# A change to a kernel

A Trainium2 kernel in raw Bass. Each change is traced through the code before it is run; then its result is given, and at the end why.

## The inputs

From the reference program:

~~~python
kernel_name = 'mk_seq_preln_d1_jaxref_r4_b5dd26'
_drawn_inputs = setup_inputs
def setup_inputs(seed: int=0):
    np.random.seed(seed)
    _w = jnp.asarray
    def _L0_attn_setup():
        import jax, jax.numpy as jnp
        import numpy as np
        B_SZ, L, D, N = (2, 512, 256, 16)
        key = jax.random.key(seed)
        ks = jax.random.split(key, 8)
        x = jax.random.normal(ks[0], (B_SZ, L, D), dtype=jnp.float32)
        s1 = 1.0 / np.sqrt(D)
        W1 = jax.random.uniform(ks[1], (D, D), minval=-s1, maxval=s1, dtype=jnp.float32)
        b1 = jax.random.uniform(ks[2], (D,), minval=-s1, maxval=s1, dtype=jnp.float32)
        W2 = jax.random.uniform(ks[3], (N, D), minval=-s1, maxval=s1, dtype=jnp.float32)
        b2 = jax.random.uniform(ks[4], (N,), minval=-s1, maxval=s1, dtype=jnp.float32)
        W3 = jax.random.uniform(ks[5], (N, D), minval=-s1, maxval=s1, dtype=jnp.float32)
        b3 = jax.random.uniform(ks[6], (N,), minval=-s1, maxval=s1, dtype=jnp.float32)
        lim = np.sqrt(6.0 / (D + N))
        A = jax.random.uniform(ks[7], (D, N), minval=-lim, maxval=lim, dtype=jnp.float32)
        return {'x': x, 'W1': W1, 'b1': b1, 'W2': W2, 'b2': b2, 'W3': W3, 'b3': b3, 'A': A}
    _L0_attn_in = _L0_attn_setup()
    def _L0_ffn_setup():
        import jax, jax.numpy as jnp
        import numpy as np
        TOP_K = 2
        key = jax.random.key(seed)
        k1, k2, k3, k4, k5 = jax.random.split(key, 5)
        B, S, D, F, E = (2, 256, 256, 512, 8)
        return {'x': jax.random.normal(k1, (B, S, D), dtype=jnp.float32), 'router_kernel_DE': jax.random.normal(k2, (D, E), dtype=jnp.float32) * 0.02, 'kernel_gating_EDF': jax.random.normal(k3, (E, D, F), dtype=jnp.float32) * 0.02, 'kernel_up_EDF': jax.random.normal(k4, (E, D, F), dtype=jnp.float32) * 0.02, 'kernel_down_EFD': jax.random.normal(k5, (E, F, D), dtype=jnp.float32) * 0.02}
    _L0_ffn_in = _L0_ffn_setup()
    _d = {'L0_attn_x': _L0_attn_in['x'], 'L0_attn_W1': _L0_attn_in['W1'], 'L0_attn_b1': _L0_attn_in['b1'], 'L0_attn_W2': _L0_attn_in['W2'], 'L0_attn_b2': _L0_attn_in['b2'], 'L0_attn_W3': _L0_attn_in['W3'], 'L0_attn_b3': _L0_attn_in['b3'], 'L0_attn_A': _L0_attn_in['A'], 'L0_ffn_router_kernel_DE': _L0_ffn_in['router_kernel_DE'], 'L0_ffn_kernel_gating_EDF': _L0_ffn_in['kernel_gating_EDF'], 'L0_ffn_kernel_up_EDF': _L0_ffn_in['kernel_up_EDF'], 'L0_ffn_kernel_down_EFD': _L0_ffn_in['kernel_down_EFD']}
    _x0 = _d['L0_attn_x']
    _d['L0_attn_x'] = jax.random.normal(jax.random.fold_in(jax.random.key(seed), 1), (8, 1024, 256), dtype=_x0.dtype)
    del _x0
    return _d
def setup_inputs(seed=0):
    import zlib
    import numpy as np
    out = dict(_drawn_inputs(seed))
    spreads = {}
    factors = {'L0_attn_b1': 2.943,
     'L0_ffn_router_kernel_DE': 5.341,
     'L0_ffn_kernel_gating_EDF': 4.648,
     'L0_ffn_kernel_up_EDF': 4.603,
     'L0_ffn_kernel_down_EFD': 4.607}
    for name, (base, spread) in spreads.items():
        noise = np.random.default_rng([zlib.crc32(name.encode()), seed]).standard_normal(out[name].shape)
        drawn = base * np.exp(spread * noise) if base else spread * noise
        out[name] = jnp.asarray(drawn.astype(out[name].dtype))
    for name, factor in factors.items():
        out[name] = (out[name] * factor).astype(out[name].dtype)
    return out
~~~

## The kernel

This version passes the check below. Parts that the changes do not touch are left out, as marked.

~~~python
import concourse.bass as bass
from concourse import mybir
from contextlib import ExitStack
P = 128
D = 256
DC = D // P
TOKENS = 8 * 1024
COLS = TOKENS // P
G = 4
GROUPS = COLS // G
N = 16
NZ = D + 2 * N
E = 8
F = 512
FC = F // P
EXPERT = 2 * DC * F + FC * D
QUARTERS = 4
Q = EXPERT // QUARTERS
TOP_K = 2
EPS = 1e-5
REGION = TOKENS + P
ID = D
WT = D + 1
ROW = D + 1 + E
TILES = -(-(TOP_K * TOKENS // P + E - 1) // 4) * 4
DUMMY = E * REGION
DUMP = TOKENS
EARLY = 6
LOOP_FROM, LOOP_TO = 3, GROUPS - 1
SLOTS = GROUPS + 2
LINKS = 35
def moe_program(nc, x_in, wz_in, bz_in, router_in, experts_in, out):
    f32, f32r, bf16 = mybir.dt.float32, mybir.dt.float32r, mybir.dt.bfloat16
    i32, u32 = mybir.dt.int32, mybir.dt.uint32
    ALU = mybir.AluOpType
    ACT = mybir.ActivationFunctionType
    X = mybir.AxisListType.X
    sorted_rows = nc.dram_tensor("sorted_rows", (DUMMY + P, ROW), f32, kind="Internal").ap()
# ... lines 39 to 41 left out
    def place(name, shape, dt):
        size = 1
        for s in shape[1:]:
            size *= s
        size *= 2 if dt == bf16 else 4
        t = nc.alloc_sbuf_tensor_at(name, shape, dt, offset=at[0])
        at[0] += -(-size // 32) * 32
        return t
# ... lines 50 to 60 left out
    rows = place("rows", [P, 2, G, ROW], f32)
    xt2 = place("xt2", [P, G // 2, DC, P], f32)
# ... lines 63 to 73 left out
    base = place("base", [P, E], f32)
    stats_x = place("stats_x", [P, G, 6], f32)
    stats_x2 = place("stats_x2", [P, G, 6], f32)
    mv1 = place("mv1", [P, G, 2], f32)
    mv2 = place("mv2", [P, G, 2], f32)
# ... lines 79 to 81 left out
    y2 = place("y2", [P, G], f32)
# ... lines 83 to 91 left out
    pos = place("pos", [P, 2, TOP_K, G], u32)
# ... lines 93 to 109 left out
    with ctx:
        def sem(name):
            return ctx.enter_context(nc.semaphore(name))
        z = ctx.enter_context(nc.psum_tensor("z", [P, G, 512], f32))
        psum = [z[:, i] for i in range(G)] + [
            ctx.enter_context(nc.psum_tensor(f"bank{i}", [P, 512], f32))[:] for i in range(G, 8)]
# ... lines 116 to 122 left out
        x_loaded = [sem(f"x_loaded{i}") for i in range(4)]
# ... lines 124 to 127 left out
        norm2 = sem("norm2")
# ... lines 129 to 131 left out
        lo1 = sem("lo1")
# ... lines 133 to 138 left out
        rs2 = sem("rs2")
        xn2 = sem("xn2")
        t2_done = sem("t2_done")
        xt2_done = sem("xt2_done")
        logits = sem("logits")
        shifted = sem("shifted")
        exps = sem("exps")
        gap = sem("gap")
        gap_exp = sem("gap_exp")
        chose = sem("chose")
        ranks = sem("ranks")
        placed = sem("placed")
        ids_in = sem("ids_in")
        scattered = [sem(f"scattered{i}") for i in range(2)]
        stage_in = [sem(f"stage_in{i}") for i in range(2)]
# ... lines 154 to 164 left out
        class Own:
            def __init__(self, eng, semaphore):
                self.eng, self.sem, self.base, self.n = eng, semaphore, 0, 0
            def mark(self, instruction):
                instruction.then_inc(self.sem, 1)
                self.n += 1
                return self.base + self.n
            def wait(self, count=None):
                self.eng.wait_ge(self.sem, self.base + self.n if count is None else count)
        def run_slots(eng, slot, own=None, per_slot=0):
            for g in range(-1, LOOP_FROM):
                slot(g, g % 4, g // 4, g)
            if own:
                start = own.base + own.n
            with eng.Fori(0, (LOOP_TO - LOOP_FROM) // 4) as j:
                if own:
                    own.base, own.n = start + j * (4 * per_slot), 0
                for u in range(LOOP_FROM, LOOP_FROM + 4):
                    slot(4 * j + u, u % 4, j + u // 4, u, j)
                if own:
                    assert own.n == 4 * per_slot, own.n
            if own:
                own.base, own.n = start + per_slot * (LOOP_TO - LOOP_FROM), 0
            for g in range(LOOP_TO, SLOTS):
                slot(g, g % 4, g // 4, g)
        def parts(u, j):
            return (u + 1 < GROUPS, 0 <= u < GROUPS, 1 <= u <= GROUPS, 2 <= u, j is not None)
        def need(eng, semaphore, value):
            if not isinstance(value, int) or value > 0:
                eng.wait_ge(semaphore, value)
        def wait_apart(eng, semaphore, value):
            eng.wait_ge(semaphore, value)
            eng.sem_inc(passed[eng], 1)
        def before(b, r, n):
            return (b - n) % 4, r - (1 if b < n else 0)
        def quarter(u, j, i):
            k = 2 * (u - LOOP_FROM) + i
            return 2 * j + k // QUARTERS, k % QUARTERS
        with nc.Block() as block:
            @block.sync
            def _(eng):
                def load_x(g, b):
                    eng.dma_start(x[:, b], x_cols[:, bass.ds(g * G, G), :]).then_inc(x_loaded[b], 16)
                def store_x2(g, b):
                    eng.wait_ge(x2_done, g + 1)
                    eng.dma_start(out_cols[:, bass.ds(g * G, G), :], x[:, b]).then_inc(x2_stored[b], 16)
                load_x(0, 0)
                eng.dma_start(wz_raw, wz_in).then_inc(wz_loaded, 16)
                eng.dma_start(bz_raw, bz_in).then_inc(wz_loaded, 16)
                eng.dma_start(router[:], router_in).then_inc(wz_loaded, 16)
                load_x(1, 1)
                load_x(2, 2)
                eng.wait_ge(wz_lo, 4)
                eng.dma_start(bz[1:2, :].bitcast(f32), bz_low).then_inc(bz_in_place, 16)
                load_x(3, 3)
                with eng.Fori(0, GROUPS // 4 - 1) as j:
                    for u in range(4):
                        g = 4 * j + 4 + u
                        store_x2(4 * j + u, u)
                        eng.wait_ge(xn2, 4 * G * j + G * (u + 1))
                        eng.wait_ge(x2_stored[u], 16 * (j + 1))
                        eng.wait_ge(wz_loaded, 48)
                        load_x(g, u)
                        for i in range(2):
                            k = 8 * j + 2 * u + i
                            eng.wait_ge(w_lo, k + 1)
                            eng.dma_start(stage[:, i], experts_in[bass.ds(k, 1), :, :]
                                          .rearrange("a p n -> p (a n)")).then_inc(stage_in[i], 16)
                for b in range(4):
                    store_x2(GROUPS - 4 + b, b)
                for b in range(4):
                    eng.wait_ge(x2_stored[b], GROUPS // 4 * 16)
# ... lines 237 to 274 left out
                def add_y(g, b):
                    eng.wait_ge(y_done, g + 1)
                    eng.tensor_tensor(x[:, b], x[:, b], sp[:], ALU.add).then_inc(x2_done, 1)
# ... lines 278 to 298 left out
            def _(eng):
                own = Own(eng, act_own)
                nc.scalar.preload_act_table_set("natural_log_exp_and_others")
                eng.wait_ge(wz_loaded, 48)
                nc.scalar.activation(wz[:, 0].rearrange("p c n -> p (c n)"), wz_raw, ACT.Copy).then_inc(wz_hi, 1)
                nc.scalar.activation(bz[0:1, :], bz_raw, ACT.Copy).then_inc(wz_hi, 1)
                eng.wait_ge(wz_lo, 4)
                eng.wait_ge(bz_in_place, 16)
                def slot(g, b, r, u, j=None):
                    enters, first, second, third, weights = parts(u, j)
                    b1, r1 = before(b, r, 1)
                    if first:
                        need(eng, z_done, g)
                        for half in range(2):
                            eng.wait_ge(t1_done, 2 * g + half + 1)
                            nc.scalar.activation(xt_hi[:, 2 * half:2 * half + 2].rearrange("p a c n -> p (a c n)"),
                                                 psum[4 + half], ACT.Copy).then_inc(hi1, 1)
                    if third:
                        eng.wait_ge(shifted, g - 1)
                        nc.scalar.activation(g32[:, 1], g32[:, 0], ACT.Exp).then_inc(exps, 1)
                    if weights:
                        for i in range(2):
                            e, q = quarter(u, j, i)
                            eng.wait_ge(stage_in[i], (g - LOOP_FROM + 1) * 16)
                            nc.scalar.activation(wall[:, bass.ds(2 * e, 1), q * Q:(q + 1) * Q]
                                                 .rearrange("p a n -> p (a n)"), stage[:, i], ACT.Copy).then_inc(w_hi, 1)
                    if second:
                        eng.wait_ge(stats2, g)
                        own.mark(nc.scalar.activation(ln2[:], mv2[:, :, 1], ACT.Ln, bias=EPS))
                        own.wait()
                        nc.scalar.activation(y2[:], ln2[:], ACT.Exp, scale=-0.5).then_inc(rs2, 1)
                    if enters:
                        eng.wait_ge(stats1, g + 2)
# ... lines 332 to 337 left out
                    if second:
                        eng.wait_ge(norm2, g)
                        if u >= 3:
                            b3, r3 = before(b, r, 3)
# ... lines 342 to 351 left out
                        own.mark(nc.scalar.activation(sp[:], sp[:], ACT.Exp, scale=-1.0))
                        own.wait()
                        nc.scalar.activation(sp[:], sp[:], ACT.Ln, bias=1.0).then_inc(soft, 1)
                    if enters:
                        eng.wait_ge(norm1, g + 2)
                        for c in range(G):
                            nc.scalar.activation(xn[:, (u + 1) % 2, c], x[:, (b + 1) % 4, c], ACT.Identity,
                                                 bias=shift[:, 0, c:c + 1], scale=rstd[:, 0, c:c + 1]).then_inc(xn1, 1)
                    if second:
                        for half in range(2):
                            eng.wait_ge(t2_done, 2 * g - 1 + half)
                            need(eng, logits, 2 * (g - 1) + half)
                            nc.scalar.activation(xt2[:].rearrange("p a c n -> p (a c n)"),
                                                 psum[6], ACT.Copy).then_inc(xt2_done, 1)
                run_slots(eng, slot, own, 4)
            @block.vector
            def _(eng):
                own = Own(eng, dve_own)
                V = nc.vector
# ... lines 371 to 373 left out
                V.tensor_copy(ones_row[:], stage[0:2, 0, 0:P]).then_inc(wz_lo, 1)
                V.tensor_copy(base[:], region[:]).then_inc(dve_own, 1)
                own.n = 1
                eng.wait_ge(wz_hi, 2)
                V.tensor_tensor(bz_low, bz_raw, bz[0:1, :].bitcast(f32), ALU.subtract).then_inc(wz_lo, 1)
                V.tensor_tensor(wz[:, 1].rearrange("p c n -> p (c n)"), wz_raw,
                                wz[:, 0].rearrange("p c n -> p (c n)").bitcast(f32), ALU.subtract).then_inc(wz_lo, 1)
                def bcast(a):
                    return a.unsqueeze(2).to_broadcast([P, G, E])
                order = prio[:].unsqueeze(1).to_broadcast([P, G, E])
# ... lines 384 to 388 left out
                def mark(instruction):
                    return own.mark(instruction)
                def rsqrt_1(mv, y0):
                    return mark(V.tensor_tensor(nw[:, 0], y0[:], y0[:], ALU.mult))
                def rsqrt_2(mv, y0):
                    return mark(V.scalar_tensor_tensor(nw[:, 1], mv[:, :, 1], EPS, nw[:, 0], ALU.add, ALU.mult))
                def rsqrt_3(mv, y0):
                    return mark(V.tensor_scalar(nw[:, 2], nw[:, 1], -0.5, 1.5, ALU.mult, ALU.add))
                def rsqrt_4(mv, y0, n):
                    return mark(V.tensor_tensor(rstd[:, n], y0[:], nw[:, 2], ALU.mult))
                def mean_shift(mv, n):
                    return V.scalar_tensor_tensor(shift[:, n], mv[:, :, 0], -1.0, rstd[:, n], ALU.mult, ALU.mult)
                def slot(g, b, r, u, j=None):
# ... lines 402 to 404 left out
                    if u == -1:
                        bn, rn = 0, 0
                    def weight(i):
                        e, q = quarter(u, j, i)
                        eng.wait_ge(w_hi, 2 * (g - LOOP_FROM) + i + 1)
                        V.tensor_tensor(
                            wall[:, bass.ds(2 * e + 1, 1), q * Q:(q + 1) * Q].rearrange("p a n -> p (a n)"),
                            stage[:, i],
                            wall[:, bass.ds(2 * e, 1), q * Q:(q + 1) * Q].rearrange("p a n -> p (a n)")
                            .bitcast(f32), ALU.subtract).then_inc(w_lo, 1)
                    if third:
                        eng.wait_ge(logits, 2 * (g - 1))
                        route = mark(V.tensor_reduce(mx, lg, X, ALU.max))
                    if first:
                        for half in range(2):
                            eng.wait_ge(hi1, 2 * g + half + 1)
                            V.tensor_tensor(xt_lo[:, 2 * half:2 * half + 2].rearrange("p a c n -> p (a c n)"),
                                            psum[4 + half],
                                            xt_hi[:, 2 * half:2 * half + 2].rearrange("p a c n -> p (a c n)")
                                            .bitcast(f32), ALU.subtract).then_inc(lo1, 1)
                    if third:
                        own.wait(route)
                        V.tensor_tensor(lsh, lg, bcast(mx), ALU.subtract).then_inc(shifted, 1)
                    if second:
                        eng.wait_ge(x2_done, g)
                        for c in range(G):
                            last = V.bn_stats(stats_x2[:, c], x[:, b1, c])
                        measured2 = mark(last)
                    if third:
                        eng.wait_ge(exps, g - 1)
                        route = mark(V.tensor_reduce(tmp4, ex, X, ALU.add))
                    if second:
                        wait_apart(eng, own.sem, measured2)
                        for c in range(G):
                            last = V.bn_aggr(mv2[:, c], stats_x2[:, c])
                        last.then_inc(stats2, 1)
                    if third:
                        own.wait(route)
                        route = mark(V.reciprocal(rec, tmp4))
                    if enters:
                        eng.wait_ge(x_loaded[bn], (rn + 1) * 16)
                        V.bn_stats(stats_x[:, 0], x[:, bn, 0])
                    if third:
                        own.wait(route)
                        route = mark(V.tensor_tensor(pr, ex, bcast(rec), ALU.mult))
                    if enters:
                        V.bn_stats(stats_x[:, 1], x[:, bn, 1])
                    if third:
                        own.wait(route)
                        route = mark(V.tensor_reduce(m1, pr, X, ALU.max))
                    if enters:
                        V.bn_stats(stats_x[:, 2], x[:, bn, 2])
                    if third:
                        own.wait(route)
                        route = mark(V.tensor_tensor(t32, pr, bcast(m1), ALU.is_equal))
                    if enters:
                        measured = mark(V.bn_stats(stats_x[:, 3], x[:, bn, 3]))
                    if third:
                        own.wait(route)
                        route = mark(V.tensor_tensor(t32, t32, order, ALU.mult))
                    if enters:
                        wait_apart(eng, own.sem, measured)
                        for c in range(G):
                            last = V.bn_aggr(mv1[:, c], stats_x[:, c])
                        last.then_inc(stats1, 1)
                    if third:
                        own.wait(route)
                        route = mark(V.tensor_reduce(best1, t32, X, ALU.max))
                    if second:
                        eng.wait_ge(rs2, g)
                        newton = rsqrt_1(mv2, y2)
                    if third:
                        own.wait(route)
                        route = mark(V.tensor_tensor(oh1, t32, bcast(best1), ALU.is_equal))
                    if second:
                        own.wait(newton)
                        newton = rsqrt_2(mv2, y2)
                    if third:
                        own.wait(route)
                        route = mark(V.scalar_tensor_tensor(pr, oh1, -2.0, pr, ALU.mult, ALU.add))
                    if second:
                        own.wait(newton)
                        newton = rsqrt_3(mv2, y2)
                    if third:
                        own.wait(route)
                        route = mark(V.tensor_reduce(tmp4, pr, X, ALU.max))
                    if second:
                        own.wait(newton)
                        newton = rsqrt_4(mv2, y2, 1)
                    if third:
                        own.wait(route)
                        V.tensor_tensor(dlt, tmp4, m1, ALU.subtract).then_inc(gap, 1)
                        route = mark(V.tensor_tensor(t32, pr, bcast(tmp4), ALU.is_equal))
                    if second:
                        own.wait(newton)
                        mean_shift(mv2, 1).then_inc(norm2, 1)
                    if weights:
                        weight(0)
                    if third:
                        own.wait(route)
                        route = mark(V.tensor_tensor(t32, t32, order, ALU.mult))
# ... lines 506 to 511 left out
                    if enters:
                        own.wait(newton)
                        newton = rsqrt_2(mv1, y1)
                    if third:
                        own.wait(route)
                        route = mark(V.tensor_tensor(oh2, t32, bcast(best2), ALU.is_equal))
                    if enters:
                        own.wait(newton)
                        newton = rsqrt_3(mv1, y1)
                    if third:
                        own.wait(route)
                        V.tensor_tensor(chosen[:], oh1, oh2, ALU.add).then_inc(chose, 1)
                    if enters:
                        own.wait(newton)
                        newton = rsqrt_4(mv1, y1, 0)
                    if third:
                        eng.wait_ge(gap_exp, g - 1)
                        route = mark(V.tensor_scalar(tmp4, edl, 1.0, None, ALU.add))
                    if enters:
                        own.wait(newton)
                        mean_shift(mv1, 0).then_inc(norm1, 1)
                    if third:
                        own.wait(route)
                        route = mark(V.reciprocal(w1, tmp4))
                    if weights:
                        weight(1)
                    if third:
                        own.wait(route)
                        both = mark(V.tensor_tensor(w2, edl, w1, ALU.mult))
                        V.tensor_tensor(t32, oh1, bcast(w1), ALU.mult)
                    if third:
                        own.wait(both)
                        both = mark(V.tensor_tensor(pr, oh2, bcast(w2), ALU.mult))
                        eng.wait_ge(ranks, g - 1)
                        route = mark(V.tensor_tensor(u32_, rank, base[:].unsqueeze(1).to_broadcast([P, G, E]), ALU.add))
                        own.wait(both)
                        both = mark(V.tensor_tensor(rows[:, u % 2, :, WT:WT + E], t32, pr, ALU.add))
                    if first:
                        eng.wait_ge(soft, g + 1)
                        summed = mark(V.tensor_tensor(bc[:], z_view[:, :, D:D + N], cc[:], ALU.mult))
                    if third:
                        own.wait(both)
                        own.wait(route)
                        both = mark(V.tensor_tensor(t32, oh1, u32_, ALU.mult))
                        route = mark(V.tensor_tensor(pr, oh2, u32_, ALU.mult))
                    if first:
                        V.scalar_tensor_tensor(sp[:], z_view[:, :, 0:D], 0.0, sp[:], ALU.max, ALU.add)\
# ... lines 559 to 561 left out
                    if third:
                        own.wait(route)
                        with nc.allow_low_precision(reason="row numbers, exact in float32"):
                            V.tensor_reduce(pos[:, u % 2, 0], t32, X, ALU.add)
                            V.tensor_reduce(pos[:, u % 2, 1], pr, X, ALU.add)
                        V.tensor_tensor(base[:], base[:], total, ALU.add).then_inc(placed, 1)
                    if first:
                        own.wait(summed)
                        eng.wait_ge(z_free, g + 1)
                        for c in range(G):
                            last = V.scalar_tensor_tensor(sp[:, c], xn[:, u % 2, c], s_bc[:, c:c + 1],
                                                          sp[:, c], ALU.mult, ALU.mult)
                        last.then_inc(y_done, 1)
                eng.sem_inc(w_lo, 2)
                run_slots(eng, slot, own, LINKS)
                eng.wait_ge(placed, GROUPS)
                own.mark(V.tensor_scalar(pads[:], base[:], pidx[:], None, ALU.add))
                own.wait()
                eng.sem_inc(pad_at, 1)
                for i in range(4):
                    eng.wait_ge(x2_stored[i], GROUPS // 4 * 16)
                kf = tile_no
                ge = flat[:, 256:256 + TILES * E].rearrange("p (k e) -> p k e", e=E)
# ... lines 585 to 615 left out
            def _(eng):
                T = nc.tensor
# ... lines 618 to 623 left out
                def slot(g, b, r, u, j=None):
                    enters, first, second, third, weights = parts(u, j)
                    def first_transposes():
                        for half in range(2):
                            eng.wait_ge(xn1, (g + 1) * G + 2 * half + 2)
                            if u >= 0:
                                eng.wait_ge(lo1, 2 * g + 1 + half)
                            for c in (2 * half, 2 * half + 1):
                                for k in range(DC):
                                    last = T.transpose(psum[4 + half][:, (c % 2 * DC + k) * P:(c % 2 * DC + k + 1) * P],
                                                       xn[:, (u + 1) % 2, c, k * P:(k + 1) * P], ident[:])
                            last.then_inc(t1_done, 1)
                    def second_transposes(half):
                        eng.wait_ge(xn2, (g - 1) * G + 2 * half + 2)
                        need(eng, xt2_done, 2 * (g - 1) + half)
                        for c in (2 * half, 2 * half + 1):
                            for k in range(DC):
                                last = T.transpose(psum[6][:, (c % 2 * DC + k) * P:(c % 2 * DC + k + 1) * P],
                                                   rows[:, (u - 1) % 2, c, k * P:(k + 1) * P], ident[:])
                        last.then_inc(t2_done, 1)
                    def route(half):
                        eng.wait_ge(xt2_done, 2 * (g - 1) + half + 1)
                        for c in (2 * half, 2 * half + 1):
                            for k in range(DC):
                                last = T.matmul(psum[7][:, c * E:(c + 1) * E], xt2[:, c % 2, k], router[:, k],
                                                start=k == 0, stop=k == DC - 1)
                        last.then_inc(logits, 1)
                    def product(c):
                        if c % 2 == 0:
                            eng.wait_ge(lo1, 2 * g + c // 2 + 1)
                        zc = psum[c][:, 0:NZ]
                        T.matmul(zc, ones_row[:], bz[:], start=True, stop=False)
                        for k in range(DC):
                            T.matmul(zc, xt_hi[:, c, k], wz[:, 0, k], start=False, stop=False)
                            T.matmul(zc, xt_hi[:, c, k], wz[:, 1, k], start=False, stop=False)
                            last = T.matmul(zc, xt_lo[:, c, k], wz[:, 0, k], start=False, stop=k == DC - 1)
                        if c == G - 1:
                            last.then_inc(z_done, 1)
                    if first:
                        need(eng, z_free, g)
                        for c in range(G):
                            product(c)
                    if third:
# ... lines 667 to 671 left out
                        for c in range(G):
                            last = T.matmul(total, ones[:], chosen[:, c], start=c == 0, stop=c == G - 1,
                                            skip_group_check=True)
                        last.then_inc(ranks, 1)
                    if second:
                        second_transposes(0)
                        if third:
                            eng.wait_ge(placed, g - 1)
                        route(0)
                        second_transposes(1)
                        route(1)
                    if enters:
                        first_transposes()
# ... lines 685 to 702 left out
        added = [sem(f"added{i}") for i in range(2)]
        def run_tiles(eng, slot, last):
            for k in range(4):
                slot(k, k, k // 4)
            with eng.Fori(0, TILES // 4 - 2) as j:
                for u in range(4, 8):
                    slot(4 * j + u, u, j + u // 4)
            for k in range(TILES - 4, TILES + last):
                slot(k, k, k // 4)
        def add_count(k, u, j, n):
            q = u % 4 - n
            return 2 * (j + (q // 4)) + q % 4 // 2 + 1
        xbank, hbank, ybank = psum[4], psum[5], psum[6]
        gates = [(z[:, 0], z[:, 1]), (z[:, 2], z[:, 3])]
        with nc.Block() as block:
            @block.sync
            def _(eng):
                late = QUARTERS * EARLY
                for i in range(QUARTERS * (E - EARLY)):
                    if i >= 2:
                        eng.wait_ge(w2_lo, i - 1)
                    eng.dma_start(stage2[:, i % 2], experts_in[late + i]).then_inc(stage2_in[i % 2], 16)
                def slot(k, u, j):
                    if u >= 2:
                        eng.wait_ge(tx_done, k - 1)
                        eng.wait_ge(ids_kept, k - 1)
                    row = eng.value_load(table[0:1, 1, bass.ds(k, 1)], min_val=0, max_val=DUMMY)
                    eng.dma_start(xg[:, u % 2], sorted_rows[bass.ds(row, P), :]).then_inc(load_row[u % 2], 16)
                run_tiles(eng, slot, 0)
            @block.gpsimd
            def _(eng):
                def keep(k, u, j):
                    wait_apart(eng, load_row[u % 2], 16 * (2 * j + u % 4 // 2 + 1))
                    eng.tensor_copy(idw[:, u % 4], xg[:, u % 2, ID:ROW].bitcast(i32)).then_inc(ids_kept, 1)
                def slot(k, u, j):
                    if u >= 3:
                        eng.wait_ge(added[(u - 3) % 2], 16 * add_count(k, u, j, 3))
                    if u + 1 < TILES:
                        keep(k + 1, u + 1, j + (1 if u % 4 == 3 else 0))
                    if u >= 2:
                        wait_apart(eng, y_ready, k - 1)
                        eng.indirect_dma_start(out, bass.IndirectOffsetOnAxis(idw[:, (u - 2) % 4, 0:1].bitcast(u32), 0),
                                               y[:, u % 2], None, compute_op=ALU.add).then_inc(added[u % 2], 16)
                keep(0, 0, 0)
                run_tiles(eng, slot, 2)
                eng.wait_ge(added[1], TILES // 2 * 16)
                eng.wait_ge(added[0], TILES // 2 * 16)
            @block.scalar
            def _(eng):
                A = nc.scalar
                for i in range(QUARTERS * (E - EARLY)):
                    eng.wait_ge(stage2_in[i % 2], 16 * (i // 2 + 1))
                    A.activation(wall[:, 2 * (EARLY + i // QUARTERS), i % QUARTERS * Q:(i % QUARTERS + 1) * Q],
                                 stage2[:, i % 2], ACT.Copy).then_inc(w2_hi, 1)
                eng.wait_ge(w2_lo, QUARTERS * (E - EARLY))
                def high_x(k, u):
                    eng.wait_ge(tx_done, k + 1)
                    if u >= 2:
                        eng.wait_ge(up_done, k - 1)
                    A.activation(xg_t[:, u % 2, 0].rearrange("p c n -> p (c n)"), xbank[:, 0:D], ACT.Copy)\
                        .then_inc(xh_done, 1)
                def slot(k, u, j):
                    if u + 1 < TILES:
                        high_x(k + 1, u + 1)
                    if u < TILES:
                        eng.wait_ge(gate_done, k + 1)
                        need(eng, th_done, k)
                        A.activation(h[:], gates[u % 2][0], ACT.Silu).then_inc(act_done, 1)
                    if 1 <= u <= TILES:
                        eng.wait_ge(th_done, k)
                        need(eng, down_done, k - 1)
                        A.activation(ht[:, 0].rearrange("p c n -> p (c n)"), hbank, ACT.Copy).then_inc(hh_done, 1)
                    if u >= 2:
                        expert = eng.value_load(table[0:1, 0, bass.ds(k - 2, 1)], min_val=0, max_val=E - 1)
                        eng.wait_ge(down_done, k - 1)
                        eng.wait_ge(ids_kept, k - 1)
                        if u >= 4:
                            eng.wait_ge(added[u % 2], 16 * add_count(k, u, j, 4))
                        A.activation(y[:, u % 2], ybank[:, 0:D], ACT.Copy,
                                     scale=idw[:, (u - 2) % 4, bass.ds(expert + 1, 1)].bitcast(f32)).then_inc(y_ready, 1)
                high_x(0, 0)
                run_tiles(eng, slot, 2)
            @block.vector
            def _(eng):
                V = nc.vector
                for i in range(QUARTERS * (E - EARLY)):
                    part = slice(i % QUARTERS * Q, (i % QUARTERS + 1) * Q)
                    e = EARLY + i // QUARTERS
                    eng.wait_ge(w2_hi, i + 1)
                    V.tensor_tensor(wall[:, 2 * e + 1, part], stage2[:, i % 2], wall[:, 2 * e, part].bitcast(f32),
                                    ALU.subtract).then_inc(w2_lo, 1)
                def low_x(k, u):
                    eng.wait_ge(xh_done, k + 1)
                    V.tensor_tensor(xg_t[:, u % 2, 1].rearrange("p c n -> p (c n)"), xbank[:, 0:D],
                                    xg_t[:, u % 2, 0].rearrange("p c n -> p (c n)").bitcast(f32),
                                    ALU.subtract).then_inc(xl_done, 1)
                def slot(k, u, j):
                    if u + 1 < TILES:
                        low_x(k + 1, u + 1)
                    if u < TILES:
                        eng.wait_ge(act_done, k + 1)
                        eng.wait_ge(up_done, k + 1)
                        V.tensor_tensor(h[:], h[:], gates[u % 2][1], ALU.mult).then_inc(h_done, 1)
                    if 1 <= u <= TILES:
                        eng.wait_ge(hh_done, k)
                        V.tensor_tensor(ht[:, 1].rearrange("p c n -> p (c n)"), hbank,
                                        ht[:, 0].rearrange("p c n -> p (c n)").bitcast(f32),
                                        ALU.subtract).then_inc(hl_done, 1)
                low_x(0, 0)
                run_tiles(eng, slot, 1)
            @block.tensor
            def _(eng):
                T = nc.tensor
                def transpose_x(k, u, j):
                    eng.wait_ge(load_row[u % 2], 16 * (2 * j + u % 4 // 2 + 1))
                    need(eng, xl_done, k)
                    for c in range(DC):
                        last = T.transpose(xbank[:, c * P:(c + 1) * P], xg[:, u % 2, c * P:(c + 1) * P], ident[:])
                    last.then_inc(tx_done, 1)
                def slot(k, u, j):
                    if u + 1 < TILES:
                        transpose_x(k + 1, u + 1, j + (1 if u % 4 == 3 else 0))
                    if u < TILES:
                        e = eng.value_load(table[0:1, 0, bass.ds(k, 1)], min_val=0, max_val=E - 1)
                        hi = wall[:, bass.ds(2 * e, 1), :].rearrange("p a n -> p (a n)")
                        lo = wall[:, bass.ds(2 * e + 1, 1), :].rearrange("p a n -> p (a n)")
                        eng.wait_ge(xl_done, k + 1)
                        if u >= 2:
                            eng.wait_ge(h_done, k - 1)
                        for which, done in ((0, gate_done), (1, up_done)):
                            bank = gates[u % 2][which]
                            for c in range(DC):
                                w = slice((which * DC + c) * F, (which * DC + c + 1) * F)
                                T.matmul(bank, xg_t[:, u % 2, 0, c], hi[:, w], start=c == 0, stop=False)
                                T.matmul(bank, xg_t[:, u % 2, 0, c], lo[:, w], start=False, stop=False)
                                last = T.matmul(bank, xg_t[:, u % 2, 1, c], hi[:, w], start=False, stop=c == DC - 1)
                            last.then_inc(done, 1)
                    if 1 <= u <= TILES:
                        eng.wait_ge(h_done, k)
                        need(eng, hl_done, k - 1)
                        for c in range(FC):
                            last = T.transpose(hbank[:, c * P:(c + 1) * P], h[:, c * P:(c + 1) * P], ident[:])
                        last.then_inc(th_done, 1)
                    if u >= 2:
                        e = eng.value_load(table[0:1, 0, bass.ds(k - 2, 1)], min_val=0, max_val=E - 1)
                        hi = wall[:, bass.ds(2 * e, 1), :].rearrange("p a n -> p (a n)")
                        lo = wall[:, bass.ds(2 * e + 1, 1), :].rearrange("p a n -> p (a n)")
                        eng.wait_ge(hl_done, k - 1)
                        need(eng, y_ready, k - 2)
                        for c in range(FC):
                            w = slice(2 * DC * F + c * D, 2 * DC * F + (c + 1) * D)
                            T.matmul(ybank[:, 0:D], ht[:, 0, c], hi[:, w], start=c == 0, stop=False)
                            T.matmul(ybank[:, 0:D], ht[:, 0, c], lo[:, w], start=False, stop=False)
                            last = T.matmul(ybank[:, 0:D], ht[:, 1, c], hi[:, w], start=False, stop=c == FC - 1)
                        last.then_inc(down_done, 1)
                eng.wait_ge(w2_lo, QUARTERS * (E - EARLY))
                transpose_x(0, 0, 0)
                run_tiles(eng, slot, 2)
def kernel(L0_attn_x, L0_attn_W1, L0_attn_b1, L0_attn_W2, L0_attn_b2, L0_attn_W3, L0_attn_b3, L0_attn_A,
# ... lines 862 to 865 left out
    def chunks(a, n):
        a = np.asarray(a)
        lead, width = a.shape[:-2], a.shape[-1]
        a = np.moveaxis(a.reshape(*lead, n, P, width), -3, -2)
        return a.reshape(*lead, P, n * width)
# ... lines 871 to 882 left out
    args = [nc.dram_tensor(name, a.shape, mybir.dt.from_np(a.dtype), kind="ExternalInput").ap()
            for name, a in arrays.items()]
    out = nc.dram_tensor("out", (TOKENS + P, D), mybir.dt.float32, kind="ExternalOutput").ap()
# ... lines 886 to 889 left out
~~~

## The check

Each version is built for the chip and then run in the instruction-level simulator with its race detector on. The run must end, and the outputs must be finite and agree with the reference within bounds. A version can fail by a data race, a semaphore race, a deadlock, NaN or inf, wrong values, a read of memory that it has not written, or a refusal by the build. The simulator fills memory that was never written with NaN and refuses most reads of bytes that still belong to an earlier tile.

## Change 1, to the kernel above

~~~diff
--- before.py
+++ after.py
@@ -28,7 +28,7 @@
 EARLY = 6
 LOOP_FROM, LOOP_TO = 3, GROUPS - 1
 SLOTS = GROUPS + 2
-LINKS = 35
+LINKS = 34
 def moe_program(nc, x_in, wz_in, bz_in, router_in, experts_in, out):
     f32, f32r, bf16 = mybir.dt.float32, mybir.dt.float32r, mybir.dt.bfloat16
     i32, u32 = mybir.dt.int32, mybir.dt.uint32
@@ -147,6 +147,7 @@
         gap_exp = sem("gap_exp")
         chose = sem("chose")
         ranks = sem("ranks")
+        counted = sem("counted")
         placed = sem("placed")
         ids_in = sem("ids_in")
         scattered = [sem(f"scattered{i}") for i in range(2)]
@@ -352,17 +353,17 @@
                         own.mark(nc.scalar.activation(sp[:], sp[:], ACT.Exp, scale=-1.0))
                         own.wait()
                         nc.scalar.activation(sp[:], sp[:], ACT.Ln, bias=1.0).then_inc(soft, 1)
+                    if second:
+                        for half in range(2):
+                            eng.wait_ge(t2_done, 2 * g - 1 + half)
+                            need(eng, logits, 2 * (g - 1) + half)
+                            nc.scalar.activation(xt2[:].rearrange("p a c n -> p (a c n)"),
+                                                 psum[6 - 2 * half], ACT.Copy).then_inc(xt2_done, 1)
                     if enters:
                         eng.wait_ge(norm1, g + 2)
                         for c in range(G):
                             nc.scalar.activation(xn[:, (u + 1) % 2, c], x[:, (b + 1) % 4, c], ACT.Identity,
                                                  bias=shift[:, 0, c:c + 1], scale=rstd[:, 0, c:c + 1]).then_inc(xn1, 1)
-                    if second:
-                        for half in range(2):
-                            eng.wait_ge(t2_done, 2 * g - 1 + half)
-                            need(eng, logits, 2 * (g - 1) + half)
-                            nc.scalar.activation(xt2[:].rearrange("p a c n -> p (a c n)"),
-                                                 psum[6], ACT.Copy).then_inc(xt2_done, 1)
                 run_slots(eng, slot, own, 4)
             @block.vector
             def _(eng):
@@ -412,9 +413,6 @@
                             stage[:, i],
                             wall[:, bass.ds(2 * e, 1), q * Q:(q + 1) * Q].rearrange("p a n -> p (a n)")
                             .bitcast(f32), ALU.subtract).then_inc(w_lo, 1)
-                    if third:
-                        eng.wait_ge(logits, 2 * (g - 1))
-                        route = mark(V.tensor_reduce(mx, lg, X, ALU.max))
                     if first:
                         for half in range(2):
                             eng.wait_ge(hi1, 2 * g + half + 1)
@@ -422,46 +420,61 @@
                                             psum[4 + half],
                                             xt_hi[:, 2 * half:2 * half + 2].rearrange("p a c n -> p (a c n)")
                                             .bitcast(f32), ALU.subtract).then_inc(lo1, 1)
-                    if third:
-                        own.wait(route)
-                        V.tensor_tensor(lsh, lg, bcast(mx), ALU.subtract).then_inc(shifted, 1)
                     if second:
                         eng.wait_ge(x2_done, g)
                         for c in range(G):
                             last = V.bn_stats(stats_x2[:, c], x[:, b1, c])
                         measured2 = mark(last)
-                    if third:
-                        eng.wait_ge(exps, g - 1)
-                        route = mark(V.tensor_reduce(tmp4, ex, X, ALU.add))
+                    if enters:
+                        eng.wait_ge(x_loaded[bn], (rn + 1) * 16)
+                        V.bn_stats(stats_x[:, 0], x[:, bn, 0])
                     if second:
                         wait_apart(eng, own.sem, measured2)
                         for c in range(G):
                             last = V.bn_aggr(mv2[:, c], stats_x2[:, c])
                         last.then_inc(stats2, 1)
                     if third:
+                        eng.wait_ge(logits, 2 * (g - 1))
+                        route = mark(V.tensor_reduce(mx, lg, X, ALU.max))
+                    if enters:
+                        V.bn_stats(stats_x[:, 1], x[:, bn, 1])
+                    if third:
+                        own.wait(route)
+                        V.tensor_tensor(lsh, lg, bcast(mx), ALU.subtract).then_inc(shifted, 1)
+                    if enters:
+                        V.bn_stats(stats_x[:, 2], x[:, bn, 2])
+                    if second:
+                        eng.wait_ge(rs2, g)
+                        newton = rsqrt_1(mv2, y2)
+                    if third:
+                        eng.wait_ge(exps, g - 1)
+                        route = mark(V.tensor_reduce(tmp4, ex, X, ALU.add))
+                    if second:
+                        own.wait(newton)
+                        newton = rsqrt_2(mv2, y2)
+                    if third:
                         own.wait(route)
                         route = mark(V.reciprocal(rec, tmp4))
-                    if enters:
-                        eng.wait_ge(x_loaded[bn], (rn + 1) * 16)
-                        V.bn_stats(stats_x[:, 0], x[:, bn, 0])
+                    if second:
+                        own.wait(newton)
+                        newton = rsqrt_3(mv2, y2)
                     if third:
                         own.wait(route)
                         route = mark(V.tensor_tensor(pr, ex, bcast(rec), ALU.mult))
-                    if enters:
-                        V.bn_stats(stats_x[:, 1], x[:, bn, 1])
+                    if second:
+                        own.wait(newton)
+                        newton = rsqrt_4(mv2, y2, 1)
                     if third:
                         own.wait(route)
                         route = mark(V.tensor_reduce(m1, pr, X, ALU.max))
-                    if enters:
-                        V.bn_stats(stats_x[:, 2], x[:, bn, 2])
+                    if second:
+                        own.wait(newton)
+                        mean_shift(mv2, 1).then_inc(norm2, 1)
+                    if enters:
+                        measured = mark(V.bn_stats(stats_x[:, 3], x[:, bn, 3]))
                     if third:
                         own.wait(route)
                         route = mark(V.tensor_tensor(t32, pr, bcast(m1), ALU.is_equal))
-                    if enters:
-                        measured = mark(V.bn_stats(stats_x[:, 3], x[:, bn, 3]))
-                    if third:
-                        own.wait(route)
-                        route = mark(V.tensor_tensor(t32, t32, order, ALU.mult))
                     if enters:
                         wait_apart(eng, own.sem, measured)
                         for c in range(G):
@@ -469,37 +482,21 @@
                         last.then_inc(stats1, 1)
                     if third:
                         own.wait(route)
+                        route = mark(V.tensor_tensor(t32, t32, order, ALU.mult))
+                        own.wait(route)
                         route = mark(V.tensor_reduce(best1, t32, X, ALU.max))
-                    if second:
-                        eng.wait_ge(rs2, g)
-                        newton = rsqrt_1(mv2, y2)
+                    if weights:
+                        weight(0)
                     if third:
                         own.wait(route)
                         route = mark(V.tensor_tensor(oh1, t32, bcast(best1), ALU.is_equal))
-                    if second:
-                        own.wait(newton)
-                        newton = rsqrt_2(mv2, y2)
-                    if third:
                         own.wait(route)
                         route = mark(V.scalar_tensor_tensor(pr, oh1, -2.0, pr, ALU.mult, ALU.add))
-                    if second:
-                        own.wait(newton)
-                        newton = rsqrt_3(mv2, y2)
-                    if third:
                         own.wait(route)
                         route = mark(V.tensor_reduce(tmp4, pr, X, ALU.max))
-                    if second:
-                        own.wait(newton)
-                        newton = rsqrt_4(mv2, y2, 1)
-                    if third:
                         own.wait(route)
                         V.tensor_tensor(dlt, tmp4, m1, ALU.subtract).then_inc(gap, 1)
                         route = mark(V.tensor_tensor(t32, pr, bcast(tmp4), ALU.is_equal))
-                    if second:
-                        own.wait(newton)
-                        mean_shift(mv2, 1).then_inc(norm2, 1)
-                    if weights:
-                        weight(0)
                     if third:
                         own.wait(route)
                         route = mark(V.tensor_tensor(t32, t32, order, ALU.mult))
@@ -536,23 +533,23 @@
                     if weights:
                         weight(1)
                     if third:
+                        eng.wait_ge(ranks, g - 1)
+                        counts = mark(V.tensor_tensor(u32_, rank, base[:].unsqueeze(1).to_broadcast([P, G, E]), ALU.add))
                         own.wait(route)
                         both = mark(V.tensor_tensor(w2, edl, w1, ALU.mult))
                         V.tensor_tensor(t32, oh1, bcast(w1), ALU.mult)
-                    if third:
+                        own.wait(counts)
+                        V.tensor_tensor(base[:], base[:], total, ALU.add).then_inc(counted, 1)
                         own.wait(both)
                         both = mark(V.tensor_tensor(pr, oh2, bcast(w2), ALU.mult))
-                        eng.wait_ge(ranks, g - 1)
-                        route = mark(V.tensor_tensor(u32_, rank, base[:].unsqueeze(1).to_broadcast([P, G, E]), ALU.add))
-                        own.wait(both)
-                        both = mark(V.tensor_tensor(rows[:, u % 2, :, WT:WT + E], t32, pr, ALU.add))
                     if first:
                         eng.wait_ge(soft, g + 1)
                         summed = mark(V.tensor_tensor(bc[:], z_view[:, :, D:D + N], cc[:], ALU.mult))
                     if third:
                         own.wait(both)
-                        own.wait(route)
-                        both = mark(V.tensor_tensor(t32, oh1, u32_, ALU.mult))
+                        both = mark(V.tensor_tensor(rows[:, u % 2, :, WT:WT + E], t32, pr, ALU.add))
+                        own.wait(both)
+                        V.tensor_tensor(t32, oh1, u32_, ALU.mult)
                         route = mark(V.tensor_tensor(pr, oh2, u32_, ALU.mult))
                     if first:
                         V.scalar_tensor_tensor(sp[:], z_view[:, :, 0:D], 0.0, sp[:], ALU.max, ALU.add)\
@@ -563,8 +560,7 @@
                         own.wait(route)
                         with nc.allow_low_precision(reason="row numbers, exact in float32"):
                             V.tensor_reduce(pos[:, u % 2, 0], t32, X, ALU.add)
-                            V.tensor_reduce(pos[:, u % 2, 1], pr, X, ALU.add)
-                        V.tensor_tensor(base[:], base[:], total, ALU.add).then_inc(placed, 1)
+                            V.tensor_reduce(pos[:, u % 2, 1], pr, X, ALU.add).then_inc(placed, 1)
                     if first:
                         own.wait(summed)
                         eng.wait_ge(z_free, g + 1)
@@ -574,7 +570,7 @@
                         last.then_inc(y_done, 1)
                 eng.sem_inc(w_lo, 2)
                 run_slots(eng, slot, own, LINKS)
-                eng.wait_ge(placed, GROUPS)
+                eng.wait_ge(counted, GROUPS)
                 own.mark(V.tensor_scalar(pads[:], base[:], pidx[:], None, ALU.add))
                 own.wait()
                 eng.sem_inc(pad_at, 1)
@@ -626,7 +622,9 @@
                     def first_transposes():
                         for half in range(2):
                             eng.wait_ge(xn1, (g + 1) * G + 2 * half + 2)
-                            if u >= 0:
+                            if u >= 1 and half == 0:
+                                eng.wait_ge(xt2_done, 2 * g)
+                            elif u >= 0:
                                 eng.wait_ge(lo1, 2 * g + 1 + half)
                             for c in (2 * half, 2 * half + 1):
                                 for k in range(DC):
@@ -635,10 +633,13 @@
                             last.then_inc(t1_done, 1)
                     def second_transposes(half):
                         eng.wait_ge(xn2, (g - 1) * G + 2 * half + 2)
-                        need(eng, xt2_done, 2 * (g - 1) + half)
+                        if half == 0:
+                            need(eng, xt2_done, 2 * (g - 1))
+                        elif u < GROUPS:
+                            eng.wait_ge(lo1, 2 * g + 1)
                         for c in (2 * half, 2 * half + 1):
                             for k in range(DC):
-                                last = T.transpose(psum[6][:, (c % 2 * DC + k) * P:(c % 2 * DC + k + 1) * P],
+                                last = T.transpose(psum[6 - 2 * half][:, (c % 2 * DC + k) * P:(c % 2 * DC + k + 1) * P],
                                                    rows[:, (u - 1) % 2, c, k * P:(k + 1) * P], ident[:])
                         last.then_inc(t2_done, 1)
                     def route(half):
@@ -675,10 +676,10 @@
                         last.then_inc(ranks, 1)
                     if second:
                         second_transposes(0)
+                        second_transposes(1)
                         if third:
-                            eng.wait_ge(placed, g - 1)
+                            eng.wait_ge(counted, g - 1)
                         route(0)
-                        second_transposes(1)
                         route(1)
                     if enters:
                         first_transposes()
~~~

### Trace

1. The hunks in order.
 - `LINKS` goes 35 to 34.
 - New semaphore `counted`.
 - ACT: the `xt2` copies move ahead of the `xn1` block, and half 1 reads `psum[6 - 2 * half]`, which is bank 4.
 - DVE: `mx`/`lsh` move behind `lo1` and `stats2`; the mv2 Newton chain and `norm2` move up; `weight(0)` moves behind `best1`.
 - DVE tail: `u32_` moves up, `base` is updated early and increments `counted`, `t32 = oh1 * u32_` loses its mark, and `placed` moves to the second `pos` reduce.
 - DVE end: the wait before `pads` is on `counted`.
 - PE: `first_transposes` half 0 waits `xt2_done`; `second_transposes(1)` goes to bank 4 and waits `lo1`; both second transposes precede `route(0)`; the `placed` wait becomes `counted`.

2. Does 34 match the marks? Newton, route and reduce marks are moved but kept in number. In the tail, the old marks were `w2`, `pr`, `u32_`, `rows`, `bc`, `t32`, `pr`. The new ones are `counts`, `w2`, `pr`, `bc`, `rows`, `pr`. One fewer gives 34, so `assert own.n == 4 * per_slot` holds if 35 held. Lines 506 to 511 and 559 to 561 are left out and unchanged.

3. Bank 4 on PE, first trips.
 - Slot -1: transposes of group 0, no guard needed.
 - Slot 0: `second` is false; half 0 of group 1 waits `lo1` 1.
 - Slot 1: `product` waits `lo1` 3 and 4; `second_transposes(1)` waits `lo1 >= 2*1+1 = 3`, so DVE has finished with group 1's half 0 in bank 4, and DVE waited `hi1` 3 before that, so ACT has too. It then writes bank 4. ACT reads it after `t2_done` 2. `first_transposes` half 0 waits `xt2_done >= 2`, which is that copy's increment.

4. Bank 4, middle and last. Slot g has 2g `xt2` copies through its end (slots 1..g), so `xt2_done >= 2*g` is exactly this slot's half 1 copy. Slot 14 writes the last group, 15. Slot 15 waits `lo1` 31 = 2*15+1. Slot 16 skips the `lo1` wait; could it overwrite slot 15's half 1 while ACT reads? `second_transposes(0)` in slot 16 waits `need(eng, xt2_done, 30)`, and slots 1 to 15 give 30. That closes it. The dropped `lo1` wait for half 0 of `first_transposes` is already met by `product(0)` on the same queue.

5. Could ACT's read of bank 4 meet DVE's `lo1` read of it? The ACT read follows `t2_done`, PE wrote only after `lo1 >= 2g+1`, and the next `lo1` read of the bank waits `hi1`, itself behind `t1_done` of the later transposes. There is no overlap. Bank 6 is now written only by half 0, guarded by `xt2_done` 2(g-1).

6. `xt2` is single. The half 1 copy waits `logits >= 2(g-1)+1`, that is `route(0)` done reading; the half 0 copy waits 2(g-1), the earlier `route(1)`. `route(half)` waits its own `xt2_done`.

7. Bank 7: DVE reads `lg` twice, then `rank`, then `total`. `counted` is incremented by the `base` add, the last of these reads, behind `own.wait(counts)` for the `rank` read. PE waits `counted` g-1 before `route(0)`. Slot 2 is the first `third` and gives `counted` 1; slot g gives g-1. No later DVE line printed in the slot reads bank 7. The next rank matmuls follow `chose` (wait lines 667 to 671 left out, unchanged); `lsh` still precedes `chose` on DVE.

8. Deadlock question: the ACT half 1 copy now depends on `route(0)`, hence on `counted` g-1 in the same slot, ahead of `xn1`. The printed DVE lines need before `counted`: `hi1`, `x2_done` g, `x_loaded`, `logits` 2(g-1) from PE slot g-1, `rs2`, `exps`, `w_hi`, `gap_exp`, `ranks`. The printed ACT lines put `hi1`, `exps`, `w_hi` and `rs2` before the copies; `gap_exp` is produced in left-out unmoved lines. `soft` is waited after `counted` and `xn1` is not waited there. `ranks` needs `chose`, which precedes both the `ranks` and `gap_exp` waits. PE's `ranks` is ahead of its second transposes. No cycle appears.

9. New DVE order against ACT order: ACT does exps, weights, `rs2`. DVE issues `stats2`, then `lsh` (`shifted`), then waits `rs2`, then `exps`. ACT's wait on `shifted` is met before DVE blocks on `rs2`. In the printed lines ACT next waits `stats1` g+2, then `norm2`; DVE gives `norm2` then `stats1` without another ACT result than `rs2` and `exps`. `weight(0)` waits `w_hi`, issued before `rs2`. `x_loaded` moved before `stats2`: the load of group g+1 comes from sync iteration g-3, needing `x2_done` g-2 and `xn2` G*(g-2), both earlier slots.

10. Newton scratch `nw` serves both chains. The mv2 chain ends at `rsqrt_4`, waited by `own.wait(newton)` before `mean_shift`; mv1's chain starts later, after `best1` and beyond. `rstd[:, 1]` and `shift[:, 1]` are written after `rs2` g, which ACT issues behind the previous slot's `xn2`; the Trainium skill's vector and PSUM pages describe ScalarE's queue as strict FIFO, and the semaphore fires at completion of an instruction following those reads. `y2` is rewritten only after `stats2` g, behind the old chain.

11. The unmarked `t32 = oh1 * u32_`: is its result visible to `tensor_reduce(pos[:, u % 2, 0], t32 ...)`? The wait is on `route`, the following `pr` product, not on `t32` itself. The Trainium skill's vector page warns that a DVE read right after a write can be stale, and that a semaphore or one intervening DVE op removes it. Here both exist: the `pr` product stands between, and its completion is waited. On the strict FIFO its completion follows `t32`'s. `bn_stats` 0 to 2 use the same form.

12. Other tail hazards. `t32 = oh1 * w1` is read by the `rows` add after `own.wait(both)` on the later `pr`. The overwrite of `t32` and `pr` follows `own.wait(both)` on `rows`. `u32_` is covered by `own.wait(counts)`. `base` is overwritten only after `counts`; the next slot reads it after many own waits. `w2` waits `route` for `w1`. `chosen` is rewritten after last slot's `ranks` wait.

13. `placed` now sits on the second `pos` reduce. The first reduce is just ahead on the same queue, and `rows` was waited through `both`. So consumers of `placed` still see rows and positions; the left-out GpSimd lines are unchanged. At the end `counted` reaches 16 (slots 2..17), so `base` is final before `pads`; the `pos` reduces precede `pads` and its `own.wait()`.

14. The operands are legal: bank 4 has 512 fp32 columns and takes four 128-column transposes. One extra semaphore is small beside the 256 on the core, of which some are reserved, though the builder's total is unseen.

15. Weighing: no fault was found. The riskiest new access is the half 1 transpose into bank 4, closed by `lo1 >= 2g+1`, then by `xt2_done >= 2*g`, and in slot 16 by `xt2_done` 30. The forecast is a pass, with some doubt left for unseen lines such as aliases of `u32_`.

Verdict before the run: it passes the check (chance of passing: 89 in 100).

### Result

The version passed the check.

## Why change 1 passed

A near version failed with a data race:

~~~text
PsumBankConflict: PSUM bank conflict (core 0): PE WRITE(bank7) and the earlier DVE READ(bank7) both use PSUM bank 7, partitions 0-31, and nothing orders them: the earlier instruction is DVE instruction #136 and engine PE is only synchronized with DVE instructions through #119.
Prior Instruction I-1418 : DVE TensorTensor out=[dt.float32@base_70_set:[[8, 128], [1, 8]]] in=[dt.float32@base_70_set:[[8, 128], [1, 8]], dt.float32@bank7_set+128:[[512, 128], [1, 8]]] op=AluOpType.add  update:S[placed]++1
[cut]
~~~

From that version to this one (the hunks that bear on the fault; 3 others are left out):

~~~diff
--- before.py
+++ after.py
@@ -148,4 +148,5 @@
         chose = sem("chose")
         ranks = sem("ranks")
+        counted = sem("counted")
         placed = sem("placed")
         ids_in = sem("ids_in")
@@ -533,14 +534,13 @@
                         weight(1)
                     if third:
+                        eng.wait_ge(ranks, g - 1)
+                        counts = mark(V.tensor_tensor(u32_, rank, base[:].unsqueeze(1).to_broadcast([P, G, E]), ALU.add))
                         own.wait(route)
                         both = mark(V.tensor_tensor(w2, edl, w1, ALU.mult))
                         V.tensor_tensor(t32, oh1, bcast(w1), ALU.mult)
-                    if third:
+                        own.wait(counts)
+                        V.tensor_tensor(base[:], base[:], total, ALU.add).then_inc(counted, 1)
                         own.wait(both)
                         both = mark(V.tensor_tensor(pr, oh2, bcast(w2), ALU.mult))
-                        eng.wait_ge(ranks, g - 1)
-                        route = mark(V.tensor_tensor(u32_, rank, base[:].unsqueeze(1).to_broadcast([P, G, E]), ALU.add))
-                        own.wait(both)
-                        both = mark(V.tensor_tensor(rows[:, u % 2, :, WT:WT + E], t32, pr, ALU.add))
                     if first:
                         eng.wait_ge(soft, g + 1)
@@ -560,6 +561,5 @@
                         with nc.allow_low_precision(reason="row numbers, exact in float32"):
                             V.tensor_reduce(pos[:, u % 2, 0], t32, X, ALU.add)
-                            V.tensor_reduce(pos[:, u % 2, 1], pr, X, ALU.add)
-                        V.tensor_tensor(base[:], base[:], total, ALU.add).then_inc(placed, 1)
+                            V.tensor_reduce(pos[:, u % 2, 1], pr, X, ALU.add).then_inc(placed, 1)
                     if first:
                         own.wait(summed)
@@ -679,5 +679,5 @@
                         second_transposes(1)
                         if third:
-                            eng.wait_ge(shifted, g - 1)
+                            eng.wait_ge(counted, g - 1)
                         route(0)
                         route(1)
~~~

The easiest place to break was PSUM bank 7. PE's `route` writes logits there, while DVE reads `rank` and `total` from the same bank. In slot g, DVE issues the `u32_` add, waits `own.wait(counts)`, then runs the `base` add `.then_inc(counted, 1)`, its last printed read of bank 7. PE waits `eng.wait_ge(counted, g - 1)` before `route(0)`. Slot 2 gives `counted` 1 and slot g gives g-1, so the wait covers the read in the same slot.

The near version waited `shifted` g-1 there instead. `lsh` raises that long before the `base` add, which stood near the slot's end and raised `placed`. The message names that DVE add, with `bank7_set` as input and `update:S[placed]++1`, against a PE write that nothing orders behind it. The PE instruction is cut off; it is likely a `route` matmul.

`route` fills columns 0 to 31 and `total` lies elsewhere in the bank, so no bytes are shared. The deciding rule, in the message and the Trainium skill's PSUM page, is that two engines on one bank and quadrant must be ordered even at disjoint columns. The starting kernel was protected by `eng.wait_ge(placed, g - 1)`. On a chip the near version would risk `PSUM_COLLISION` (not run).

The trace in hindsight. The forecast was right. Step 7 decided it: it follows `counted` from the last bank 7 read to `route(0)`. Step 15 nevertheless ranked bank 4 as riskiest; the near failure was in bank 7.

Step 10 is false in its source: "vector and PSUM pages describe ScalarE's queue as strict FIFO". The PSUM and TensorE pages say so; the vector page does not. The order itself stands.

Other numbers recount: six tail marks against seven, `lo1` 31 in slot 15, `xt2_done` 30 in slot 16, `counted` 16 over slots 2 to 17.

Steps 7, 8, 10 and 13 lean partly on left-out lines (the rank matmul's wait, `gap_exp`, the `xn2` producer, the GpSimd consumers). The pass settles these doubts, and `LINKS`, for the simulator only.

To carry over. When a wait before a PSUM write is swapped for an earlier semaphore, list every other engine's reads and writes of that bank and quadrant, disjoint columns included, and check, engine by engine, that the new semaphore is raised by the last of them, by a later compute instruction of that engine, or behind a wait for it or an explicit drain of that engine, unless another wait that the writing engine has already passed covers it.
